# A change to a kernel

A Trainium2 kernel in raw Bass. Each change is traced through the code before it is run; then its result is given, and at the end why.

## The inputs

From the reference program:

~~~python
kernel_name = 'mk_decoder_preln_d2_seqx_r8_58d4a9'
~~~

The reference program's inputs, by name, type and shape:

~~~text
x: float32 [4, 512, 128]
ctx_1024: float32 [4, 32, 128]
fside_BxSxS2_0: float32 [4, 512, 32]
mask_Bx1xS2_ik0: int32 [4, 1, 32]
mask_BxSxS2_ik1: int32 [4, 512, 32]
L0_attn_w_qkv: float32 [128, 384]
L0_attn_wo: float32 [128, 128]
L0_attn_lambda_q1: float32 [8]
L0_attn_lambda_q2: float32 [8]
L0_attn_lambda_k1: float32 [8]
L0_attn_lambda_k2: float32 [8]
L0_attn_norm_w: float32 [16, 8]
L0_ffn_gate_w: float32 [8, 128]
L0_ffn_gate_up_proj: float32 [8, 128, 256]
L0_ffn_down_proj: float32 [8, 128, 128]
L1_attn_Wq: float32 [128, 1024]
L1_attn_Wk: float32 [128, 256]
L1_attn_Wv: float32 [128, 256]
L1_attn_Wo: float32 [1024, 128]
L1_xattn_wq_k: float32 [128, 128]
L1_xattn_wq_b: float32 [128]
L1_xattn_wk_k: float32 [128, 128]
L1_xattn_wk_b: float32 [128]
L1_xattn_wv_k: float32 [128, 128]
L1_xattn_wv_b: float32 [128]
L1_xattn_wo_k: float32 [128, 128]
L1_xattn_wo_b: float32 [128]
L1_ffn_wg_red: float32 [16, 128]
L1_ffn_wg: float32 [8, 16]
L1_ffn_w1: float32 [8, 128, 512]
L1_ffn_b1: float32 [8, 512]
L1_ffn_w2: float32 [8, 512, 128]
L1_ffn_b2: float32 [8, 128]
~~~

## The kernel

This version passes the check below. Parts that the changes do not touch are left out, as marked.

~~~python
from contextlib import ExitStack
import concourse.bass as bass
from concourse import mybir
F32 = mybir.dt.float32
BF16 = mybir.dt.bfloat16
I32 = mybir.dt.int32
ALU = mybir.AluOpType
ACT = mybir.ActivationFunctionType
AX_X = mybir.AxisListType.X
P = 128
B, S, D = 4, 512, 128
SB = S // P
NT = B * SB
KEYS = 32
E = 8
# ... lines 16 to 23 left out
def wait(eng, sem, value):
    if isinstance(value, int) and value <= 0:
        return
    eng.wait_ge(sem, value)
def spread(ap, axis, n):
    ap = ap.unsqueeze(axis)
    shape = list(ap.shape)
    shape[axis] = n
    return ap.broadcast_to(shape)
class Scope:
# ... lines 34 to 40 left out
    def sb(self, name, shape, dt=F32):
        return self.ctx.enter_context(self.nc.sbuf_tensor(f"{self.prefix}_{name}", shape, dt))
    def ps(self, name, shape, dt=F32):
        return self.ctx.enter_context(self.nc.psum_tensor(f"{self.prefix}_{name}", shape, dt))
    def sem(self, name):
        self.sems.append(self.nc.alloc_semaphore(f"{self.prefix}_{name}"))
        return self.sems[-1]
    def block(self):
        return self.ctx.enter_context(self.nc.Block())
class Chain:
    def __init__(self, eng, sem):
        self.eng, self.sem, self.n = eng, sem, 0
    def __call__(self, ins):
        self.n += 1
        ins.then_inc(self.sem, 1)
        self.eng.wait_ge(self.sem, self.n)
class LayerNorm:
    EPS = 1e-5
    def __init__(self, sc, g, psum, rows=None, tag="ln"):
# ... lines 60 to 65 left out
        self.stat, self.aggr, self.eps = sc.sem(tag + "_stat"), sc.sem(tag + "_aggr"), sc.sem(tag + "_eps")
        self.rstd_s, self.norm = sc.sem(tag + "_rstd"), sc.sem(tag + "_norm")
        self.turned, self.xt = sc.sem(tag + "_turned"), sc.sem(tag + "_xt")
    def vector_stats(self, dve, x_ready=None, batches=range(B)):
        for b in batches:
            if x_ready is not None:
                x_ready(dve, b)
            for n in range(SB * b, SB * b + SB):
                dve.bn_stats(self.stats[:, n, :], self.g.X[:, n, :]).then_inc(self.stat, 1)
# ... lines 75 to 84 left out
    def vector_norm(self, dve, batches=range(B)):
        for b in batches:
            dve.wait_ge(self.rstd_s, b + 1)
            for n in range(SB * b, SB * b + SB):
                dve.tensor_scalar(self.rows[:, n, 0:D], self.g.X[:, n, :], self.mv[:, n, 0:1],
                                  self.rstd[:, n:n + 1], ALU.subtract, ALU.mult).then_inc(self.norm, 1)
    def tensor(self, pe, batches=range(B)):
        for b in batches:
            pe.wait_ge(self.norm, SB * (b + 1))
            wait(pe, self.xt, b + 1 - len(self.psum))
            for t in range(SB):
                last = pe.transpose(self.psum[b % len(self.psum)][:, t * P:(t + 1) * P], self.rows[:, SB * b + t, 0:D],
                                    self.g.ident[:, :])
            last.then_inc(self.turned, 1)
    def scalar(self, act, batches=range(B)):
        for b in batches:
            act.wait_ge(self.turned, b + 1)
            act.activation(self.g.XT[:, b * S:(b + 1) * S], self.psum[b % len(self.psum)][:, :], ACT.Copy
                           ).then_inc(self.xt, 1)
    def vector_copy(self, dve, b):
        dve.wait_ge(self.turned, b + 1)
        dve.tensor_copy(self.g.XT[:, b * S:(b + 1) * S], self.psum[b % len(self.psum)][:, :]).then_inc(self.xt, 1)
    def ready(self, eng, b):
        eng.wait_ge(self.xt, b + 1)
FH = 512
FC = FH // P
GD = 16
TILES1 = NT + E - 1
# ... lines 113 to 119 stand in the diff
HD0 = D // H0
HALF = HD0 // 2
QUADS = 8
UNITS = B * QUADS
# ... lines 124 to 127 left out
def stage_project0(nc, g, dram, out):
    with ExitStack() as ctx:
        sc = Scope(nc, ctx, "p0")
# ... lines 131 to 137 left out
        x_in = [sc.sem(f"x_in{b}") for b in range(B)]
        w_in, const, tok0, tok1, qkv, s_hi, s_v, s_rest, s_mid, s_lo = (
            sc.sem(n) for n in ("w_in", "const", "q_padded", "k_padded", "qkv", "hi_done", "v_done", "rest_done", "mid_done",
# ... lines 141 to 143 left out
        small_in, s_small, s_smallc = sc.sem("small_in"), sc.sem("small_turned"), sc.sem("small_copied")
        placed = {n: sc.sem("placed_" + n) for n in ("pool", "act", "act_hi", "dve")}
# ... lines 146 to 158 left out
        def _(sp):
            for b in range(B):
                sp.dma_start(g.X[:, SB * b:SB * b + SB, :],
                             dram["x"][b].rearrange("(t p) d -> p t d", p=P)).then_inc(x_in[b], 16)
            sp.dma_start(wqkv[:, :], dram["L0_attn_w_qkv"]).then_inc(w_in, 16)
            sp.dma_start(ctx_rows[:, :, :], dram["ctx_1024"].rearrange("b k d -> k b d")).then_inc(small_in, 16)
            sp.dma_start(gw[:, :], dram["L0_ffn_gate_w"]).then_inc(small_in, 16)
# ... lines 166 to 168 left out
            for n in ("wk", "wv", "wq", "wo"):
                sp.dma_start(g.c1[n][:, :], dram[f"L1_xattn_{n}_k"]).then_inc(g.c1_in, 16)
            for n in ("bv", "bo"):
                sp.dma_start(g.c1[n][:, :], dram[f"L1_xattn_w{n[1]}_b"].partition_broadcast(P)).then_inc(g.c1_in, 16)
# ... lines 173 to 175 left out
            for dst, name in ((g.c1_mask, "mask_BxSxS2_ik1"), (g.c1_gp, "fside_BxSxS2_0")):
                sp.dma_start(dst[:, :, :], dram[name].rearrange("b (t p) k -> p (b t) k", p=P)).then_inc(g.c1_in, 16)
        @block.gpsimd
        def _(pool):
            pool.memset(g.mhalf[:, :], -0.5).then_inc(const, 1)
            pool.memset(g.ident[:, :], 0.0).then_inc(const, 1)
            pool.wait_ge(const, 2)
            pool.affine_select(out=g.ident[:, :], in_=g.ident[:, :], compare_op=ALU.not_equal, fill=1.0, base=0,
                               pattern=[[-1, P]], channel_multiplier=1).then_inc(const, 1)
            pool.wait_ge(const, 3)
            pool.tensor_copy(g.ident16[:, :], g.ident[:, :]).then_inc(const, 1)
# ... lines 187 to 220 left out
        def _(pe):
# ... lines 222 to 231 left out
            pe.wait_ge(small_in, 32)
            for b in range(B):
                pe.transpose(ln.psum[0][:, KEYS * b:KEYS * b + KEYS], ctx_rows[:, b, :], g.ident[0:KEYS, 0:KEYS])
            pe.transpose(ln.psum[0][:, P:P + E], gw[:, :], g.ident[0:E, 0:E]).then_inc(s_small, 1)
        @block.scalar
        def _(act):
# ... lines 238 to 243 left out
            for n in range(NT):
                k = n % 2
                act.wait_ge(qkv, n + 1)
                act.activation(g.v_tok[:, QUADS * (n // SB):QUADS * (n // SB) + QUADS, n % SB, :],
                               bank[k][:, 2 * D:3 * D].rearrange("p (g w) -> p g w", g=QUADS), ACT.Copy).then_inc(s_v, 1)
# ... lines 249 to 251 left out
                act.activation(hi[:, k, :], bank[k][:, 0:2 * D], ACT.Copy).then_inc(s_hi, 1)
# ... lines 253 to 260 left out
            act.activation(g.ctx_t[:, :], ln.psum[0][:, 0:P], ACT.Copy).then_inc(s_smallc, 1)
            act.activation(g.gwt[:, :], ln.psum[0][:, P:P + E], ACT.Copy).then_inc(s_smallc, 1)
def stage_attention0(nc, g):
    with ExitStack() as ctx:
        sc = Scope(nc, ctx, "a0")
# ... lines 266 to 306 left out
        (lastc, last_ms, last_rt, last_done, nw_in, nws, used, laid, zero, diag_in, mask_in, s_bias, s_y, s_res, s_lg, s_l1, s_nm, s_z, s_e, s_sum, s_r, s_w, s_wt,
         s_o, s_x) = (sc.sem(n) for n in (
# ... lines 309 to 314 left out
        (row_in, row_out, turn_in, turn_out, cut, nm, pv, os_, rl, vgs, comb, pc, vzero, lam_in, lam) = (
            sc.sem(n) for n in (
# ... lines 317 to 320 left out
        SIX = 6
        CHAIN = 9
# ... lines 323 to 357 left out
        def _(sp):
            for n, name in enumerate(("L0_attn_lambda_q1", "L0_attn_lambda_k1", "L0_attn_lambda_q2",
                                      "L0_attn_lambda_k2")):
                sp.dma_start(lamv[:, n, :], g.dram[name].partition_broadcast(P)).then_inc(lam_in, 16)
            for b in range(B):
                sp.dma_start(nw[:, QUADS * b:QUADS * b + QUADS, :, :].rearrange("p g h d -> p (g h) d"),
                             g.dram["L0_attn_norm_w"].partition_broadcast(P)).then_inc(nw_in, 16)
# ... lines 365 to 367 left out
            for t in range(SB):
                sp.dma_start(diag[KEYS * t:KEYS * t + KEYS, :, t, :],
                             g.dram["ctx_1024"].rearrange("b k d -> k b d")).then_inc(diag_in, 16)
            for u in range(2):
                sp.dma_start(g.m0_wgu[u][:, :], g.dram["L0_ffn_gate_up_proj"][u]).then_inc(g.m0_in[u], 16)
                sp.dma_start(g.m0_wdn[u][:, :], g.dram["L0_ffn_down_proj"][u]).then_inc(g.m0_in[u], 16)
# ... lines 374 to 523 left out
        def _(dve):
# ... lines 525 to 581 left out
            def stats2(b):
                dve.wait_ge(s_x, b + 1)
# ... lines 584 to 639 left out
        def _(act):
            act.wait_ge(lam, 2)
            act.activation(lams[:, 2:4], lams[:, 0:2], ACT.Exp).then_inc(lam, 1)
            def copy_acc(i, r):
                act.wait_ge(pv, 4 * (i - 1) + 4 * SIX * r)
                act.activation(o_sb[:, :], acc[:, :], ACT.Copy).then_inc(os_, 1)
            def body(i, r):
                if has_out(i) and not has_turn(i):
                    copy_acc(i, r)
                for what, k in turn_items(i):
# ... lines 650 to 659 left out
                    elif what == "out":
                        wait(act, used, (i - 3) // 2 + SIX // 2 * r)
                        act.activation(o_tok[:, :, :],
                                       turned[n % 3][:, :].rearrange("p (n w) -> p n w", w=32)[:, :, 0:2 * HW],
                                       ACT.Copy).then_inc(turn_out, 1)
                    else:
                        act.activation(q2[i % 2][:, :], turned16[n % 3][:, 0:S], ACT.Copy).then_inc(turn_out, 1)
# ... lines 667 to 670 left out
            def cross_copy(b):
                act.wait_ge(s_w, b + 1)
                act.activation(cwt[:, b, :], turned[2][:, 0:P], ACT.Copy).then_inc(s_wt, 1)
# ... lines 674 to 686 left out
        def _(pool):
# ... lines 688 to 700 left out
            def body(i, r):
                if has_row(i):
# ... lines 703 to 706 left out
                    base = 4 * i + 4 * SIX * r
# ... lines 708 to 713 left out
                    pool.wait_ge(cut, base + 1)
                    pool.tensor_tensor(v[:, :, :, SHIFT], nmax[u][:, :, :], none[:, :, :], ALU.add).then_inc(cut, 1)
                    pool.wait_ge(cut, base + 2)
                    pool.tensor_tensor(left[:, :, :], nmax[u][:, :, :], v[:, :, :, SHIFT],
                                       ALU.subtract).then_inc(cut, 1)
                    pool.wait_ge(cut, base + 3)
                    pool.tensor_tensor(v[:, :, :, SHIFT + 1], left[:, :, :], none[:, :, :], ALU.add).then_inc(cut, 1)
                    pool.wait_ge(cut, base + 4)
                    pool.tensor_tensor(v[:, :, :, SHIFT + 2], left[:, :, :], v[:, :, :, SHIFT + 1],
                                       ALU.subtract).then_inc(nm, 1)
                if has_out(i) and i < N + 1:
                    m = (i - 3) // 2
                    base = 2 + CHAIN * m + CHAIN * SIX // 2 * r
# ... lines 727 to 730 left out
                    pool.wait_ge(pc, base + 1)
                    o = o_tok[:, :, :].rearrange("p n (u w) -> p n u w", w=HW)[:, :, :, 0:HD0]
                    pool.tensor_tensor(o_n[:, :, :, :], o, spread(rsum[:, :, :], 3, HD0), ALU.mult).then_inc(used, 1)
# ... lines 734 to 746 left out
                if has_norm(i) and i < N + 2:
                    m = (i - 4) // 2
                    base = 2 + CHAIN * m + CHAIN * SIX // 2 * r
                    pairs = both[:, :, :, :, :].rearrange("p h t u d -> p (h t u) d")
                    pool.wait_ge(pc, base + 2)
                    pool.tensor_tensor(sq[:, :, :], pairs, pairs, ALU.mult).then_inc(pc, 1)
                    pool.wait_ge(pc, base + 3)
                    pool.tensor_tensor(sq4[:, :, :], sq[:, :, 0:4], sq[:, :, 4:8], ALU.add).then_inc(pc, 1)
                    pool.wait_ge(pc, base + 4)
                    pool.tensor_tensor(sq2[:, :, :], sq4[:, :, 0:2], sq4[:, :, 2:4], ALU.add).then_inc(pc, 1)
                    pool.wait_ge(pc, base + 5)
                    pool.tensor_tensor(ms[:, :], sq2[:, :, 0], sq2[:, :, 1], ALU.add).then_inc(pc, 1)
                    pool.wait_ge(pc, base + 6)
                    pool.tensor_tensor(ms[:, :], ms[:, :], eps8[:, :], ALU.add).then_inc(pc, 1)
                    pool.wait_ge(pc, base + 7)
                    pool.tensor_tensor(rms[:, :], ms[:, :], g.mhalf[:, 0:4 * SB], ALU.pow).then_inc(pc, 1)
                    pool.wait_ge(pc, base + 8)
                    pool.tensor_tensor(pairs, pairs, spread(rms[:, :], 2, HD0), ALU.mult).then_inc(pc, 1)
                    pool.wait_ge(pc, base + 9)
# ... lines 766 to 778 left out
class Router:
    def __init__(self, sc, g):
# ... lines 781 to 787 left out
        self.logit_s, self.shifted, self.exp, self.chain, self.done = (
            sc.sem(n) for n in ("rt_logits", "rt_shifted", "rt_exp", "rt_chain", "rt_done"))
# ... lines 790 to 792 left out
    def softmax(self, dve, link, logits):
        dve.wait_ge(self.logit_s, 1)
        link(dve.tensor_reduce(self.v[:, :], logits, AX_X, ALU.max, negate=True))
        dve.tensor_tensor(self.p[:, :, :], logits, spread(self.v[:, :], 2, E), ALU.add).then_inc(self.shifted, 1)
# ... lines 797 to 806 left out
    def top2(self, dve, logits, eps):
# ... lines 808 to 816 left out
        for last in (False, True):
# ... lines 818 to 820 left out
            if not last:
                link(dve.tensor_tensor(self.p[:, :, :], self.p[:, :, :], spread(self.v[:, :], 2, E), ALU.mult))
        dve.tensor_tensor(self.route[:, :, :].rearrange("p e n -> p n e"), self.p[:, :, :],
                          spread(self.v[:, :], 2, E), ALU.mult).then_inc(self.done, 1)
    def top1(self, dve, logits):
# ... lines 826 to 828 left out
        dve.tensor_tensor(self.route[:, :, :].rearrange("p e n -> p n e"), self.pick[0][:, :, :],
                          spread(self.score[:, :], 2, E), ALU.mult).then_inc(self.done, 1)
def stage_mixture0(nc, g):
    with ExitStack() as ctx:
        sc = Scope(nc, ctx, "m0")
        route_ps = sc.ps("route_logits", [P, 512])
        rt = Router(sc, g)
        gate = [sc.ps(f"gate{i}", [P, S]) for i in range(2)]
        up = [sc.ps(f"up{i}", [P, S]) for i in range(2)]
        down = [sc.ps(f"down{i}", [P, SB, D]) for i in range(2)]
        wgu, wdn, w_in = g.m0_wgu, g.m0_wdn, g.m0_in
# ... lines 840 to 847 stand in the diff
        T = E * B
        def run(eng, body):
            body(0, True)
            with eng.Fori(1, E // 2) as r:
                body(r, False)
        @block.sync
        def _(sp):
            def body(r, first):
                for u in range(2):
# ... lines 857 to 860 left out
                    sp.dma_start(wgu[u][:, :], g.dram["L0_ffn_gate_up_proj"][e]).then_inc(w_in[u], 16)
                    sp.dma_start(wdn[u][:, :], g.dram["L0_ffn_down_proj"][e]).then_inc(w_in[u], 16)
            run(sp, body)
        @block.tensor
        def _(pe):
# ... lines 866 to 870 left out
            def down_of(t, u):
                pe.wait_ge(s_h, t + 1)
                wait(pe, s_x, t - 1)
# ... lines 874 to 908 left out
        def _(dve):
            def add(t, e, u):
                dve.wait_ge(s_dn, t + 1)
                for i in range(SB):
                    n = SB * (u % B) + i
                    x = g.X[:, n, :]
                    last = dve.scalar_tensor_tensor(out=x, in0=down[u % 2][:, i, :], scalar=rt.route[:, e, n:n + 1],
                                                    in1=x, op0=ALU.mult, op1=ALU.add)
                last.then_inc(s_x, 1)
# ... lines 918 to 930 left out
            add(T - 1, E - 1, 2 * B - 1)
        @block.gpsimd
        def _(pool):
            pool.memset(blank[:, :, :], 0.0).then_inc(blank_s, 1)
            pool.dma_start(g.m1_wgr[:, :], g.dram["L1_ffn_wg_red"]).then_inc(small_in, 16)
# ... lines 936 to 943 stand in the diff
                    pool.wait_ge(blank_d, 16 * k)
                pool.iota(blank[:, :, D], pattern=[[1, BLANK // P]], base=NT * P + k * BLANK,
                          channel_multiplier=BLANK // P, allow_small_or_imprecise_dtypes=True).then_inc(blank_s, 1)
# ... lines 947 to 961 stand in the diff
                      allow_small_or_imprecise_dtypes=True).then_inc(hm, 1)
            pool.iota(g.m1_which[:, :], pattern=[[1, E]], base=0, channel_multiplier=0,
                      allow_small_or_imprecise_dtypes=True).then_inc(hm, 1)
            pool.iota(g.m1_cnt[:, :], pattern=[[REGION, E]], base=0, channel_multiplier=0,
# ... lines 966 to 976 stand in the diff
UNITS1 = B * HKV
PAIRS = GROUP // 2
ITEMS = PAIRS * SB
BLOCKS = (0, 1, 2, 3)
def stage_attention1(nc, g):
    with ExitStack() as ctx:
        sc = Scope(nc, ctx, "a1")
        score = [sc.ps(f"score{i}", [P, 2, S]) for i in range(2)]
        turn = [sc.ps(f"turn{i}", [P, S]) for i in range(2)]
        acc = sc.ps("acc", [P, S])
        misc = sc.ps("misc", [P, S])
        ln = LayerNorm(sc, g, turn)
        LAG, RING = 3, 4
# ... lines 990 to 995 left out
        k_s = [sc.sb(f"k_s{i}", [P, S]) for i in range(2)]
        q_s = [[sc.sb(f"q_s{i}{j}", [P, S]) for j in range(PAIRS)] for i in range(2)]
        prob = [sc.sb(f"prob{i}", [P, 2, S]) for i in range(RING)]
        pt = [[sc.sb(f"pt{i}{j}", [P, SB, S]) for j in range(2)] for i in range(PAIRS)]
        ct = [sc.sb(f"ct{i}", [P, S]) for i in range(PAIRS)]
# ... lines 1001 to 1004 left out
        w_q_in = [sc.sem(f"wq_in{i}") for i in range(2)]
        copied = [sc.sem(f"turn_copied{j}") for j in range(2)]
        (wv_in, wo_in, cz, v_mm, v_ev, vcp, pj, pje, s_s, mx, ex, ri, scl, tps, pvs, cte, ys, ye) = (
            sc.sem(n) for n in (
# ... lines 1009 to 1031 left out
        def _(sp):
            def load(i, r):
                h = (i + 2 * r) % HKV
                sp.dma_start(wq[i % 2][:, :], g.dram["L1_attn_Wq"].rearrange("d (h w) -> h d w", h=HKV)[h]).then_inc(
# ... lines 1036 to 1039 left out
            sp.dma_start(wv[:, :], g.dram["L1_attn_Wv"]).then_inc(wv_in, 16)
            load(0, 0)
            load(1, 0)
            sp.dma_start(wo[:, :, :], g.dram["L1_attn_Wo"].rearrange("(a w) d -> w a d", w=P)).then_inc(wo_in, 16)
            for e in range(0, E, 2):
                sp.dma_start(g.m1_w2[:, e:e + 2, :, :],
                             g.dram["L1_ffn_w2"][e:e + 2].rearrange("e (f p) d -> p e f d", p=P)).then_inc(g.m1_in, 16)
# ... lines 1047 to 1054 left out
        def _(pool):
            pool.memset(causal[:, :], 0.0).then_inc(cz, 1)
            pool.wait_ge(cz, 1)
            pool.affine_select(out=causal[:, :], in_=causal[:, :], compare_op=ALU.is_ge, fill=-1e30, base=0,
                               pattern=[[-1, P]], channel_multiplier=1).then_inc(cz, 1)
            ln.gpsimd(pool)
            pool.wait_ge(v_ev, NT)
            def body(i, r):
                if has_unit(i):
                    wait(pool, pvs, PAIRS * (i - 1) + 2 * PAIRS * r)
                    pool.tensor_copy(v_s[i % 2][:, :, :], vals[:, i + 2 * r, :, :]).then_inc(vcp, 1)
                    for it in range(ITEMS):
# ... lines 1067 to 1069 left out
                        pool.tensor_tensor(pr, pr, spread(rinv[:, t % RING, :], 2, width), ALU.mult).then_inc(scl, 1)
            run(pool, body)
        @block.tensor
        def _(pe):
# ... lines 1074 to 1137 left out
            def body(i, r):
                for it in range(ITEMS):
                    if has_unit(i):
                        scores_of(i, r, it)
                    back, it2 = unit_of(i, it - LAG)
# ... lines 1143 to 1165 left out
        def _(act):
            ln.scalar(act)
            for n in range(NT):
                act.wait_ge(v_mm, n + 1)
                act.activation(vals[:, HKV * (n // SB):HKV * (n // SB) + HKV, n % SB, :],
                               score[n // 2 % 2][:, n % 2, 0:HKV * HD1].rearrange("p (h d) -> p h d", h=HKV),
                               ACT.Copy).then_inc(v_ev, 1)
            def copy_projection(i, r, which):
                act.wait_ge(pj, 3 * i + which + 1 + 6 * r)
                if which == 0:
                    act.activation(k_s[i % 2][:, :], misc[:, :], ACT.Copy, scale=float(HD1) ** -0.5).then_inc(pje, 1)
                else:
                    act.activation(q_s[i % 2][which - 1][:, :], misc[:, :], ACT.Copy).then_inc(pje, 1)
# ... lines 1179 to 1187 left out
            def copy_turn(i, r, it, j):
# ... lines 1189 to 1191 left out
                act.activation(pt[p][j][:, 0:sb + 1, sb * P:(sb + 1) * P],
                               turn[j][:, 0:(sb + 1) * P].rearrange("p (a s) -> p a s", s=P),
                               ACT.Copy).then_inc(copied[j], 1)
            def copy_context(i, r, p):
                act.wait_ge(pvs, PAIRS * i + p + 1 + 2 * PAIRS * r)
                wait(act, ys, i + 2 * r)
                act.activation(ct[p][:, :], acc[:, :], ACT.Copy).then_inc(cte, 1)
            def body(i, r):
                for it in range(ITEMS):
                    back, it2 = unit_of(i, it - LAG)
# ... lines 1202 to 1219 left out
        def _(dve):
# ... lines 1221 to 1238 left out
            def body(i, r):
                for it in range(ITEMS):
                    if has_unit(i):
                        max_of(i, r, it)
                    back, it2 = unit_of(i, it - 1)
                    if has_unit(back) and back >= 0:
                        invert(back, r, it2)
                    back, it2 = unit_of(i, it - LAG)
# ... lines 1247 to 1264 left out
def stage_cross1_mixture1(nc, g, out):
    with ExitStack() as ctx:
        sc = Scope(nc, ctx, "c1")
# ... lines 1268 to 1273 left out
        hmask = sc.sb("hmask", [P, H2])
# ... lines 1275 to 1285 left out
        on = [sc.sb(f"on{i}", [P, SB, D]) for i in range(2)]
        ot = [sc.sb(f"ot{i}", [P, S]) for i in range(2)]
        (hm, vz, s_bias, c4, s_kt, s_ktc, s_kd, s_v, s_vd, s_q, s_qc, s_lg, s_l1, s_nm, s_z, s_e, s_sum,
         s_r, s_w, s_wt, s_wtc, s_o, s_on, s_ot, s_otc, s_y, s_x, s_xb) = (sc.sem(n) for n in (
# ... lines 1290 to 1293 left out
        xe, wg_n, cnt = g.m1_xe, g.m1_wg, g.m1_cnt
# ... lines 1295 to 1301 left out
        down = [tail[:, :], flat[5]]
        route_t, bias_ps = flat[5], [proj[:, :], flat[0]]
# ... lines 1304 to 1312 left out
        pick16 = sc.sb("pick16", [P, NT, E], BF16)
        rts = sc.sb("rts", [P, NT, E])
        rtt = sc.sb("rtt", [P, P])
# ... lines 1316 to 1326 left out
        eid_i = sc.sb("eid_i", [P, TILES1], I32)
# ... lines 1328 to 1330 left out
        b1s = sc.sb("b1s", [P, TILES1, FC])
        w1 = [sc.sb(f"w1{i}", [P, FH]) for i in range(3)]
        xs = sc.sb("xs", [P, TILES1, ROW1])
        token = sc.sb("token", [P, TILES1], I32)
# ... lines 1335 to 1343 stand in the diff
        (prep, wn, wnd, prep_c, r_logit, r_shift, r_exp, s_pick, s_rank, chain, s_pos, s_rts, s_rtt, s_rttc, s_bo, s_bx,
         s_map, s_b1, scat, s_id, s_xp, s_xc, s_w1, s_up, s_h, s_dn, s_ys, s_fin, stored) = (sc.sem(n) for n in (
             "prepared", "norm_pool", "norm", "prep_copied", "route_logits", "route_shifted", "route_exp", "picked",
# ... lines 1347 to 1352 stand in the diff
        def width(p): return PASSES[p][1] - PASSES[p][0]
        def span(p): return slice(*PASSES[p])
        STATS, NORM, TURN, PROJ = {1: 2, 5: 3}, {2: 2, 6: 3}, {0: 1, 3: 2, 7: 3}, {1: 1, 4: 2, 8: 3}
        def batch(s): return s // SB
# ... lines 1357 to 1359 left out
        def _(sp):
            sp.wait_ge(s_map, 2)
            sp.wait_ge(scat, 16 * NT)
            for t in range(T):
                first = sp.value_load(row_i[0:1, t:t + 1], min_val=0, max_val=SLOTS1 - P)
# ... lines 1365 to 1377 stand in the diff
            pool.wait_ge(hm, 1)
            pool.affine_select(out=hmask[:, :], in_=hmask[:, :], compare_op=ALU.is_ge, fill=0.0, base=0,
                               pattern=[[-HD2, H2]], channel_multiplier=1).then_inc(hm, 1)
            pool.wait_ge(hm, 2)
            pool.affine_select(out=hmask[:, :], in_=hmask[:, :], compare_op=ALU.is_ge, fill=0.0, base=HD2 - 1,
                               pattern=[[HD2, H2]], channel_multiplier=-1).then_inc(hm, 1)
# ... lines 1384 to 1387 left out
            for step in range(STEPS):
                s = step
                if has(s):
                    pool.wait_ge(s_nm, s + 1)
                    pool.tensor_tensor(w[s % 3][:, :, :], w[s % 3][:, :, :], spread(nmax[:, s % 3, :], 2, KEYS),
                                       ALU.add).then_inc(s_z, 1)
                s = step - 1
                if has(s):
                    pool.wait_ge(s_e, s + 1)
                    wait(pool, s_wt, s - 1)
                    pool.tensor_tensor(wg[s % 2][:, :, :], w[s % 3][:, :, :], spread(g.c1_gp[:, s, :], 1, H2),
# ... lines 1399 to 1401 left out
                if step % SB == 0 and 1 <= step // SB <= B:
                    b = step // SB - 1
                    pool.wait_ge(ln.norm, SB * (b + 1))
                    x = g.X[:, SB * b:SB * b + SB, :]
                    pool.tensor_tensor(x, x, spread(g.c1["bo"][:, :], 1, SB), ALU.add).then_inc(s_xb, 1)
                if step == 4:
                    pool.wait_ge(wnd, 3)
                    pool.tensor_tensor(wnorm[:, 2:3], wnorm[:, 0:1], wnorm[:, 1:2], ALU.pow).then_inc(wn, 1)
                if step in (10, 14):
# ... lines 1411 to 1416 stand in the diff
            ln2.gpsimd(pool, (2,))
            scatter(0, 0, SB)
            ln2.gpsimd(pool, (3,))
            scatter(0, SB, 2 * SB)
# ... lines 1421 to 1430 stand in the diff
                wait(pe, s_qc, b)
                ln.tensor(pe, (b,))
            def project(b):
                ln.ready(pe, b)
                pe.matmul(proj[:, :], g.c1["wq"][:, :], g.XT[:, b * S:(b + 1) * S], start=True, stop=True).then_inc(s_q, 1)
# ... lines 1436 to 1452 left out
            def rank_of(p):
                pe.wait_ge(s_pick, p + 1)
                n0, w = PASSES[p][0], width(p)
                pe.matmul(rank_ps[p][:, 0:w, :], g.m1_below[:, :], pick16[:, span(p), :], start=True, stop=False,
# ... lines 1457 to 1472 left out
            for step in range(STEPS):
# ... lines 1474 to 1499 left out
                if closes(s):
                    b = batch(s)
                    pe.wait_ge(s_on, b + 1)
                    wait(pe, s_x, b)
# ... lines 1504 to 1514 left out
                if step == 9:
                    pe.wait_ge(s_qc, B)
                    pe.wait_ge(wnd, 6)
                    pe.transpose(proj[:, 0:E * FC], g.m1_b1r[:, :], g.ident[0:E * FC, 0:E * FC]).then_inc(prep, 1)
                    pe.transpose(proj[0:GD, P:P + E], wgu[:, :], g.ident[0:E, 0:E]).then_inc(prep, 1)
# ... lines 1520 to 1532 left out
                if step == 20:
                    route_logits(1, (2,))
            ln2.tensor(pe, (3,))
# ... lines 1536 to 1550 stand in the diff
                pe.transpose(xps[t % 2][:, 0:P], xs[:, t, 0:D], g.ident[:, :]).then_inc(s_xp, 1)
            def up_of(t):
                pe.wait_ge(s_w1, t + 1)
                pe.wait_ge(s_xc, t + 1)
                wait(pe, s_h, FC * (t - 1))
                for f in range(FC):
                    last = pe.matmul(up[t % 2][:, f, :], w1[t % 3][:, f * P:(f + 1) * P], xst[t % 2][:, :],
                                     start=True, stop=True)
                last.then_inc(s_up, 1)
            def down_of(t):
                wait(pe, s_ys, t - 1)
                e = pe.value_load(eid_i[0:1, t:t + 1], min_val=0, max_val=E - 1)
                for f in range(FC):
                    pe.wait_ge(s_h, FC * t + f + 1)
                    last = pe.matmul(down[t % 2][:, 0:D], hid[t % 2][:, f, :],
                                     g.m1_w2[:, bass.ds(e, 1), f, :].rearrange("p o d -> p (o d)"),
# ... lines 1567 to 1571 left out
            for t in range(T):
                if t + 1 < T:
# ... lines 1574 to 1576 left out
                    down_of(t - 1)
            down_of(T - 1)
        @block.scalar
        def _(act):
# ... lines 1581 to 1586 stand in the diff
            act.wait_ge(g.c1_in, 16 * C1_LOADS)
            act.wait_ge(s_kt, 1)
            act.activation(kt[:, :, :].rearrange("p b k -> p (b k)"),
                           logits[0][:, 0:4, :].rearrange("p h k -> p (h k)"), ACT.Identity,
# ... lines 1591 to 1593 left out
            for step in range(STEPS):
# ... lines 1595 to 1599 left out
                if has(s):
                    act.wait_ge(s_wt, s + 1)
                    wait(act, s_o, s - 1)
                    act.activation(wt[s % 2][:, :, :], turn[s % 2][:, :, :], ACT.Copy).then_inc(s_wtc, 1)
# ... lines 1604 to 1606 left out
                    act.activation(w[s % 3][:, :, :], w[s % 3][:, :, :], ACT.Exp).then_inc(s_e, 1)
                s = step - 4
                if closes(s):
                    b = batch(s)
# ... lines 1611 to 1616 stand in the diff
                    act.activation(wgut[:, :], proj[0:GD, P:P + E], ACT.Copy).then_inc(prep_c, 1)
                if step == 10:
                    act.wait_ge(prep, 3)
                    act.activation(wge[:, :], proj[:, 2 * P:2 * P + E], ACT.Copy).then_inc(prep_c, 1)
                if step == 12:
                    ln2.scalar(act, (0,))
                if step == 16:
                    ln2.scalar(act, (1,))
                if step == 17:
                    exp_of(0)
# ... lines 1627 to 1637 stand in the diff
                act.wait_ge(s_up, t + 1)
                for f in range(FC):
                    act.activation(hid[t % 2][:, f, :], up[t % 2][:, f, :], ACT.Gelu, bias=b1s[:, t, f:f + 1]
                                   ).then_inc(s_h, 1)
        @block.vector
        def _(dve):
            dve.memset(ones8[:, :], 1.0).then_inc(wnd, 1)
            dve.memset(wnorm[:, 1:2], 0.5).then_inc(wnd, 1)
            dve.tensor_copy(ctx4[:, :, :, :], spread(g.ctx_t[:, :].rearrange("p (b k) -> p b k", k=KEYS), 2, 4)
# ... lines 1647 to 1651 left out
            dve.wait_ge(hm, 3)
            def place_keys(b):
                dve.tensor_tensor(kd[:, b, :, :], spread(kt[:, b, :], 1, H2), spread(hmask[:, :], 2, KEYS), ALU.mult
# ... lines 1655 to 1667 left out
            def choose(p):
# ... lines 1669 to 1671 left out
                dve.tensor_tensor(rp[:, span(p), :], logit, spread(rv[:, span(p)], 2, E), ALU.add).then_inc(r_shift, 1)
            def pick(p):
# ... lines 1674 to 1682 left out
                dve.tensor_tensor(pick16[:, n, :], top, spread(rv[:, n], 2, E), ALU.is_equal).then_inc(s_pick, 1)
            def place_rows(p):
# ... lines 1685 to 1690 left out
                dve.tensor_copy(pos_i[:, n], pos[:, n]).then_inc(s_pos, 1)
            dve.wait_ge(s_bias, 1)
            for step in range(STEPS):
# ... lines 1694 to 1738 left out
                if closes(s):
# ... lines 1740 to 1743 left out
                    dve.tensor_tensor(x, x, tail[:, :].rearrange("p (t d) -> p t d", d=D), ALU.add).then_inc(s_x, 1)
                    dve.wait_ge(s_x, b + 1)
# ... lines 1746 to 1771 left out
            link(dve.tensor_tensor(past[:, :, :], spread(tend[:, :], 1, T), spread(g.m1_nth[:, :], 2, E), ALU.is_le))
            link(dve.reduce_sum(eid[:, :], past[:, :, :], AX_X))
            link(dve.tensor_scalar(eid[:, :], eid[:, :], float(E - 1), None, ALU.min))
            dve.tensor_copy(eid_i[:, :], eid[:, :]).then_inc(s_map, 1)
            link(dve.tensor_tensor(past[:, :, :], spread(g.m1_which[:, :], 1, T), spread(eid[:, :], 2, E), ALU.is_equal))
            link(dve.tensor_tensor(shift_e[:, :], tiles[:, :], tend[:, :], ALU.subtract))
            link(dve.scalar_tensor_tensor(out=shift_e[:, :], in0=g.m1_which[:, :], scalar=float(NT), in1=shift_e[:, :],
                                          op0=ALU.mult, op1=ALU.add))
            link(dve.tensor_tensor(moved[:, :, :], past[:, :, :], spread(shift_e[:, :], 1, T), ALU.mult))
            link(dve.reduce_sum(row[:, :], moved[:, :, :], AX_X))
# ... lines 1782 to 1832 stand in the diff
        g = Globals()
        g.dram = dram
        g.X = sc.sb("X", [P, NT, D])
        g.XN = sc.sb("XN", [P, NT, D])
        g.XT = sc.sb("XT", [P, B * S])
        g.ident = sc.sb("ident", [P, P])
# ... lines 1839 to 1846 left out
        g.m0_in = [sc.sem(f"m0_in{i}") for i in range(2)]
        g.weights = {"wo0": (g.wo0[:, :], dram["L0_attn_wo"])}
        g.w_in = {name: sc.sem("in_" + name) for name in g.weights}
        g.m1_in = sc.sem("m1_in")
# ... lines 1851 to 1854 left out
        g.c1_in = sc.sem("c1_in")
        with ExitStack() as ctx0:
            s0 = Scope(nc, ctx0, "t")
            g.v_tok = s0.sb("v_tok", [P, UNITS, SB, 2 * HD0])
            with ExitStack() as ctx1:
# ... lines 1860 to 1862 left out
                stage_project0(nc, g, dram, out)
                stage_attention0(nc, g)
        with ExitStack() as ctx2:
            s2 = Scope(nc, ctx2, "m")
            g.m1_w2 = s2.sb("m1_w2", [P, E, FC, D])
            g.m1_w1 = s2.sb("m1_w1", [P, E, FH])
# ... lines 1869 to 1875 stand in the diff
            g.m1_which = s2.sb("m1_which", [P, E])
# ... lines 1877 to 1883 stand in the diff
def kernel(**inputs):
    import numpy as _np
    import concourse.bacc as _bacc
    from concourse.bass_utils import run_bass_kernel_spmd as _run
    nc = _bacc.Bacc("TRN2", target_bir_lowering=False, num_devices=1)
    arrays, dram = {}, {}
    for name in INPUTS:
        a = _np.ascontiguousarray(inputs[name])
        arrays[name] = a
        dram[name] = nc.dram_tensor(name, a.shape, mybir.dt.from_np(a.dtype), kind="ExternalInput").ap()
    out = nc.dram_tensor("out", (B, S, D), F32, kind="ExternalOutput").ap()
    decoder(nc, dram, out)
    r = _run(nc, [arrays], core_ids=[0])
    return r.results[0]["out"]
~~~

## The check

Each version is built for the chip and then run in the instruction-level simulator with its race detector on. The run must end, and the outputs must be finite and agree with the reference within bounds. A version can fail by a data race, a semaphore race, a deadlock, NaN or inf, wrong values, a read of memory that it has not written, or a refusal by the build. The simulator fills memory that was never written with NaN and refuses most reads of bytes that still belong to an earlier tile. The race detector takes semaphore waits and drains, with what follows from them, as order. Queue order serves between TensorE's matmuls and transposes, except in the row-tile case below; on another engine it does not order a compute instruction's write after an earlier compute instruction's read, whatever the distance. It also counts as data races, when nothing orders them, two engines on one PSUM bank and 32-partition quadrant, reads included; two matmuls from different row tiles of one tiling mode into one bank and quadrant; and two Pool instructions in which different Q7 cores both read or both write the same 16 partitions, the cores being counted from each operand's start partition. A wait on an engine's compute instruction covers its earlier compute instructions. Most reads of SBUF or PSUM bytes last written under another tensor's name are refused, padding included.

## Change 1, to the kernel above

~~~diff
--- before.py
+++ after.py
@@ -113,7 +113,8 @@
 REGION = NT * P
 SLOTS1 = (E - 1) * REGION + TILES1 * P
 BLANK = SLOTS1 // 9
-ROW1 = D + 2
+RES1 = D + 2
+ROW1 = RES1 + D
 class Globals:
     pass
 H0 = 16
@@ -840,8 +841,6 @@
         silu = [sc.sb(f"silu{i}", [P, S]) for i in range(2)]
         hid = [sc.sb(f"hid{i}", [P, S]) for i in range(2)]
         blank = sc.sb("blank", [P, BLANK // P, ROW1])
-        b2r = sc.sb("b2r", [P, D])
-        hmask = sc.sb("hmask", [P, NT])
         s_gu, s_silu, s_h, s_dn, s_x = (sc.sem(n) for n in ("gate_up", "silu", "hidden", "down", "residual"))
         small_in, blank_s, blank_d, hm = (sc.sem(n) for n in ("small_in", "blank_set", "slots_blank", "constants"))
         block = sc.block()
@@ -936,8 +935,9 @@
             pool.dma_start(g.m1_wg[:, :], g.dram["L1_ffn_wg"]).then_inc(small_in, 16)
             pool.dma_start(g.m1_b1r[:, :], g.dram["L1_ffn_b1"].rearrange("e (f p) -> (e f) p", p=P)
                            ).then_inc(small_in, 16)
-            for n in range(NT):
-                pool.dma_start(b2r[n * E:(n + 1) * E, :], g.dram["L1_ffn_b2"]).then_inc(small_in, 16)
+            pool.dma_start(g.m1_b2[:, :, :].rearrange("p e d -> p (e d)"),
+                           g.dram["L1_ffn_b2"].rearrange("e d -> (e d)").unsqueeze(0).broadcast_to([P, E * D])
+                           ).then_inc(small_in, 16)
             pool.wait_ge(blank_s, 1)
             for k in range(SLOTS1 // BLANK):
                 if k:
@@ -947,15 +947,8 @@
                 pool.wait_ge(blank_s, k + 2)
                 pool.dma_start(g.m1_xs_d[k * BLANK:(k + 1) * BLANK, :].rearrange("(p a) d -> p a d", p=P),
                                blank[:, :, :]).then_inc(blank_d, 16)
-            pool.memset(hmask[:, :], 1.0).then_inc(hm, 1)
+            pool.memset(g.m1_ones16[:, :], 1.0).then_inc(hm, 1)
             pool.wait_ge(hm, 1)
-            pool.affine_select(out=hmask[:, :], in_=hmask[:, :], compare_op=ALU.is_ge, fill=0.0, base=0,
-                               pattern=[[-E, NT]], channel_multiplier=1).then_inc(hm, 1)
-            pool.wait_ge(hm, 2)
-            pool.affine_select(out=hmask[:, :], in_=hmask[:, :], compare_op=ALU.is_ge, fill=0.0, base=E - 1,
-                               pattern=[[E, NT]], channel_multiplier=-1).then_inc(hm, 1)
-            pool.memset(g.m1_ones16[:, :], 1.0).then_inc(hm, 1)
-            pool.wait_ge(hm, 4)
             pool.affine_select(out=g.m1_below[:, :], in_=g.m1_ones16[:, :], compare_op=ALU.is_ge, fill=0.0, base=-1,
                                pattern=[[1, P]], channel_multiplier=-1).then_inc(hm, 1)
             pool.iota(g.m1_nth[:, :], pattern=[[1, TILES1]], base=0, channel_multiplier=0,
@@ -966,11 +959,8 @@
                       allow_small_or_imprecise_dtypes=True).then_inc(hm, 1)
             pool.iota(g.m1_xe[:, :, D], pattern=[[P, NT]], base=0, channel_multiplier=1,
                       allow_small_or_imprecise_dtypes=True).then_inc(hm, 1)
-            pool.wait_ge(small_in, 16 * (3 + NT))
-            pool.wait_ge(hm, 9)
-            pool.tensor_tensor(g.m1_b2d[:, :, :], spread(b2r[:, :], 1, NT), spread(hmask[:, :], 2, D),
-                               ALU.mult).then_inc(hm, 1)
-            pool.wait_ge(hm, 10)
+            pool.wait_ge(small_in, 16 * 4)
+            pool.wait_ge(hm, 6)
             pool.wait_ge(blank_d, 16 * (SLOTS1 // BLANK))
 HQ, HKV, HD1 = 16, 4, 64
 GROUP = HQ // HKV
@@ -1335,9 +1325,9 @@
         xst = [sc.sb(f"xst{i}", [P, P]) for i in range(2)]
         hid = [sc.sb(f"hid{i}", [P, FC, P]) for i in range(2)]
         ysb = sc.sb("ysb", [P, 4, D])
-        yg = sc.sb("yg", [P, NT, D])
+        b2s = sc.sb("b2s", [P, 2, D])
         warm = sc.sb("warm", [P, 1])
-        xs_d, y_d = g.m1_xs_d, g.m1_y_d
+        xs_d, out_rows = g.m1_xs_d, out.rearrange("b s d -> (b s) d")
         xs_in = [sc.sem(f"xs_in{t}") for t in range(TILES1)]
         back = [sc.sem(f"back{b}") for b in range(B)]
         y_out = [sc.sem(f"y_out{i}") for i in range(4)]
@@ -1347,6 +1337,7 @@
              "ranked", "rank_chain", "position", "route_token", "route_turned", "route_copied", "bias_out",
              "bias_placed", "tile_map", "tile_bias", "scattered", "slot_token", "x_turned", "x_copied", "w1_copied",
              "up", "hidden", "down", "y_scaled", "final", "stored"))
+        s_b2, s_res = sc.sem("bias_row"), sc.sem("residual_row")
         T = TILES1
         block = sc.block()
         STEPS = NT + 7
@@ -1365,13 +1356,6 @@
                 sp.dma_start(xs[:, t, :], xs_d[bass.ds(first, P), :]).then_inc(xs_in[t], 16)
             for i in range(4):
                 sp.wait_ge(y_out[i], 16 * len(range(i, T, 4)))
-            for b in range(B):
-                sp.dma_start(yg[:, SB * b:SB * b + SB, :],
-                             y_d[S * b:S * (b + 1), :].rearrange("(t p) d -> p t d", p=P)).then_inc(back[b], 16)
-            for b in range(B):
-                sp.wait_ge(s_fin, b + 1)
-                sp.dma_start(out[b].rearrange("(t p) d -> p t d", p=P), g.X[:, SB * b:SB * b + SB, :]).then_inc(stored, 16)
-            sp.wait_ge(stored, 16 * B)
         @block.gpsimd
         def _(pool):
             pool.memset(hmask[:, :], float(HD2) ** -0.5).then_inc(hm, 1)
@@ -1411,6 +1395,7 @@
                     ln2.gpsimd(pool, (step // SB - 2,))
             def scatter(p, n0, n1):
                 pool.wait_ge(s_pos, p + 1)
+                pool.wait_ge(s_res, n1 // SB)
                 for n in range(n0, n1):
                     pool.indirect_dma_start(out=xs_d, out_offset=bass.IndirectOffsetOnAxis(ap=pos_i[:, n:n + 1], axis=0),
                                             in_=xe[:, n, :], in_offset=None).then_inc(scat, 16)
@@ -1421,10 +1406,12 @@
             scatter(1, *PASSES[1])
             scatter(2, *PASSES[2])
             for t in range(T):
-                pool.wait_ge(s_id, t + 1)
+                pool.wait_ge(s_id, t // 2 + 1)
                 pool.wait_ge(s_ys, t + 1)
-                pool.indirect_dma_start(out=y_d, out_offset=bass.IndirectOffsetOnAxis(ap=token[:, t:t + 1], axis=0),
-                                        in_=ysb[:, t % 4, :], in_offset=None).then_inc(y_out[t % 4], 16)
+                pool.indirect_dma_start(out=out_rows,
+                                        out_offset=bass.IndirectOffsetOnAxis(ap=token[:, t:t + 1], axis=0),
+                                        in_=ysb[:, t % 4, :], in_offset=None, bounds_check=NT * P - 1,
+                                        oob_is_err=False).then_inc(y_out[t % 4], 16)
         @block.tensor
         def _(pe):
             def turn_rows(b):
@@ -1536,15 +1523,6 @@
             route_logits(2, (3,))
             rank_of(1)
             rank_of(2)
-            pe.wait_ge(s_rts, 1)
-            pe.wait_ge(s_x, B)
-            pe.transpose(route_t[:, 0:P], rts[:, :, :].rearrange("p n e -> p (n e)"), g.ident[:, :]).then_inc(s_rtt, 1)
-            pe.wait_ge(s_rttc, 1)
-            pe.wait_ge(s_pos, 3)
-            for b in range(B):
-                wait(pe, s_bx, b - 1)
-                pe.matmul(bias_ps[b % 2], rtt[:, :], g.m1_b2d[:, SB * b:SB * b + SB, :].rearrange("p n d -> p (n d)"),
-                          start=True, stop=True).then_inc(s_bo, 1)
             def turn_of(t):
                 pe.wait_ge(xs_in[t], 16)
                 wait(pe, s_xc, t - 1)
@@ -1581,6 +1559,9 @@
             def copy_q(b):
                 act.wait_ge(s_q, b + 1)
                 act.activation(qt[:, b, :], proj[:, :], ACT.Identity, bias=g.c1_bqk[:, 0:1]).then_inc(s_qc, 1)
+            def keep_rows(b):
+                act.wait_ge(s_x, b + 1)
+                act.activation(xe[:, SB * b:SB * b + SB, RES1:ROW1], g.X[:, SB * b:SB * b + SB, :], ACT.Copy).then_inc(s_res, 1)
             def exp_of(p):
                 act.wait_ge(r_shift, p + 1)
                 act.activation(rp[:, span(p), :], rp[:, span(p), :], ACT.Exp).then_inc(r_exp, 1)
@@ -1611,6 +1592,8 @@
                     act.wait_ge(s_ot, b + 1)
                     wait(act, s_y, b - 1)
                     act.activation(ot[b % 2][:, :], tail[:, :], ACT.Copy).then_inc(s_otc, 1)
+                if step in (10, 14, 18):
+                    keep_rows(step // SB - 2)
                 if step == 9:
                     act.wait_ge(prep, 2)
                     act.activation(b1t[:, :, :].rearrange("p e f -> p (e f)"), proj[:, 0:E * FC], ACT.Copy).then_inc(prep_c, 1)
@@ -1627,11 +1610,10 @@
                 if step == 19:
                     ln2.scalar(act, (2,))
             exp_of(1)
+            keep_rows(3)
             ln2.scalar(act, (3,))
             exp_of(2)
             act.activation(warm[:, :], g.mhalf[:, 0:1], ACT.Gelu)
-            act.wait_ge(s_rtt, 1)
-            act.activation(rtt[:, :], route_t[:, 0:P], ACT.Copy).then_inc(s_rttc, 1)
             act.wait_ge(s_b1, 2)
             for t in range(T):
                 wait(act, s_dn, t - 1)
@@ -1782,51 +1764,50 @@
             link(dve.tensor_tensor(row[:, :], row[:, :], g.m1_nth[:, :], ALU.add))
             link(dve.tensor_scalar(row[:, :], row[:, :], float(P), None, ALU.mult))
             dve.tensor_copy(row_i[:, :], row[:, :]).then_inc(s_map, 1)
-            dve.tensor_tensor(rts[:, :, :], pick16[:, :, :], spread(xe[:, :, D + 1], 2, E), ALU.mult).then_inc(s_rts, 1)
             dve.wait_ge(prep_c, 3)
             for f in range(FC):
                 last = dve.tensor_tensor(b1w[:, :, f, :], past[:, :, :], spread(b1t[:, :, f], 1, T), ALU.mult)
             last.then_inc(s_b1, 1)
             dve.wait_ge(s_b1, 1)
             dve.reduce_sum(b1s[:, :, :], b1w[:, :, :, :], AX_X).then_inc(s_b1, 1)
+            expert = {}
             def copy_w1(t):
                 if t == 0:
                     dve.wait_ge(g.m1_in, 16 * E)
                 wait(dve, s_up, t - 2)
-                e = dve.value_load(eid_i[0:1, t:t + 1], min_val=0, max_val=E - 1)
-                dve.tensor_copy(w1[t % 3][:, :], g.m1_w1[:, bass.ds(e, 1), :].rearrange("p o h -> p (o h)")
+                expert[t] = dve.value_load(eid_i[0:1, t:t + 1], min_val=0, max_val=E - 1)
+                dve.tensor_copy(w1[t % 3][:, :], g.m1_w1[:, bass.ds(expert[t], 1), :].rearrange("p o h -> p (o h)")
                                 ).then_inc(s_w1, 1)
             def copy_x(t):
                 dve.wait_ge(s_xp, t + 1)
                 wait(dve, s_up, t - 1)
                 dve.tensor_copy(xst[t % 2][:, :], xps[t % 2][:, 0:P]).then_inc(s_xc, 1)
             def copy_y(t):
-                dve.tensor_copy(token[:, t:t + 1], xs[:, t, D:D + 1]).then_inc(s_id, 1)
+                dve.scalar_tensor_tensor(out=b2s[:, t % 2, :], in0=g.m1_b2[:, bass.ds(expert[t], 1), :].rearrange("p o d -> p (o d)"),
+                                         scalar=xs[:, t, D + 1:D + 2], in1=xs[:, t, RES1:ROW1], op0=ALU.mult,
+                                         op1=ALU.add).then_inc(s_b2, 1)
                 dve.wait_ge(s_dn, t + 1)
+                dve.wait_ge(s_b2, t + 1)
                 if t >= 4:
                     dve.wait_ge(y_out[t % 4], 16 * (t // 4))
-                dve.tensor_scalar(ysb[:, t % 4, :], down[t % 2][:, 0:D], xs[:, t, D + 1:D + 2], None, ALU.mult
-                                  ).then_inc(s_ys, 1)
+                dve.scalar_tensor_tensor(out=ysb[:, t % 4, :], in0=down[t % 2][:, 0:D], scalar=xs[:, t, D + 1:D + 2],
+                                         in1=b2s[:, t % 2, :], op0=ALU.mult, op1=ALU.add).then_inc(s_ys, 1)
             dve.wait_ge(s_map, 1)
             copy_w1(0)
             copy_w1(1)
-            for b in range(B):
-                dve.wait_ge(s_bo, b + 1)
-                x = g.X[:, SB * b:SB * b + SB, :]
-                dve.tensor_tensor(x, x, bias_ps[b % 2].rearrange("p (n d) -> p n d", d=D), ALU.add).then_inc(s_bx, 1)
             for t in range(T):
                 if t >= 2:
                     copy_w1(t)
                 copy_x(t)
+                if t % 2 == 1 or t == T - 1:
+                    t0 = t // 2 * 2
+                    for q in range(t0, t + 1):
+                        dve.wait_ge(xs_in[q], 16)
+                    dve.tensor_copy(token[:, t0:t + 1], xs[:, t0:t + 1, D]).then_inc(s_id, 1)
                 if t >= 2:
                     copy_y(t - 2)
             copy_y(T - 2)
             copy_y(T - 1)
-            dve.wait_ge(s_bx, B)
-            for b in range(B):
-                dve.wait_ge(back[b], 16)
-                x = g.X[:, SB * b:SB * b + SB, :]
-                dve.tensor_tensor(x, x, yg[:, SB * b:SB * b + SB, :], ALU.add).then_inc(s_fin, 1)
 def decoder(nc, dram, out, stages=6):
     with ExitStack() as ctx:
         sc = Scope(nc, ctx, "g")
@@ -1869,7 +1850,7 @@
             g.m1_wgr = s2.sb("m1_wgr", [GD, D])
             g.m1_wg = s2.sb("m1_wg", [E, GD])
             g.m1_b1r = s2.sb("m1_b1r", [E * FC, P])
-            g.m1_b2d = s2.sb("m1_b2d", [P, NT, D])
+            g.m1_b2 = s2.sb("m1_b2", [P, E, D])
             g.m1_ones16 = s2.sb("m1_ones16", [P, P], BF16)
             g.m1_below = s2.sb("m1_below", [P, P], BF16)
             g.m1_nth = s2.sb("m1_nth", [P, TILES1])
@@ -1877,7 +1858,6 @@
             g.m1_cnt = s2.sb("m1_cnt", [P, E])
             g.m1_xe = s2.sb("m1_xe", [P, NT, ROW1])
             g.m1_xs_d = nc.dram_tensor("xs_sorted", (SLOTS1, ROW1), F32).ap()
-            g.m1_y_d = nc.dram_tensor("y_tokens", (NT * P + SLOTS1, D), F32).ap()
             for stage in (stage_mixture0, stage_attention1):
                 stage(nc, g)
             stage_cross1_mixture1(nc, g, out)
~~~

### Trace

1. Hunks in order.
 - Constants: `ROW1` goes from 130 to 258, `RES1` = 130.
 - Mixture0: `b2r` and `hmask` go. One broadcast DMA fills `g.m1_b2`. The `hm` and `small_in` totals change.
 - Last stage: `yg` gives way to `b2s`, and `y_d` to `out_rows`. Semaphores `s_b2` and `s_res` are new.
 - SP: the read-back of `yg` and the store of X go.
 - Pool: `scatter` gains an `s_res` wait. The final scatter goes to `out_rows` with a bounds check, under `t // 2 + 1` on `s_id`.
 - PE: the route transpose and the four bias matmuls go, with their waits.
 - ACT: `keep_rows` is new and the `rtt` copy goes.
 - DVE: `rts`, the bias adds and the final adds go. `expert[t]`, paired token copies and two `scalar_tensor_tensor` in `copy_y` come.
 - Globals: `m1_b2d` becomes `m1_b2` and `m1_y_d` goes.

2. Counts in mixture0. `small_in` has four DMAs (`m1_wgr`, `m1_wg`, `m1_b1r`, `m1_b2`), so 64 = `16 * 4`. `hm`: the old wait of 9 covered hmask memset, two selects, ones16, below, nth, which, cnt and xe. Without the three hmask instructions it is 6. `m1_below` reads `m1_ones16` after `hm` ≥ 1. Both totals agree. The `m1_b2` source is `[P, 1024]` with step 0 on the partition axis, the destination `[P, 1024]`. A source may repeat.

3. Blank slots. SLOTS1 = 7·2048 + 23·128 = 17280, BLANK = 1920, 15 rows per partition. `blank` is memset over all 258 columns, so residual and weight columns of unused slots are 0, and column D holds 2048 + k·1920 + …, always at least 2048. No NaN enters from an unused slot.

4. Who writes each column of `xe` before `scatter` reads `xe[:, n, :]`? Column D comes from the iota in mixture0 under the same name. The normalized columns and D+1 were already read before the change, under `s_pos`. Columns 130:258 come from `keep_rows`. `scatter(0, 0, SB)` waits `s_res` 1, the next 2, then `n1 // SB` for the later passes. The `PASSES` bounds are left out, but `route_logits(1, (2,))`, `route_logits(2, (3,))` and `scatter(0, SB, 2 * SB)` point to 8, 12 and 16, hence 3 and 4. Those are the `s_res` values of their batches.

5. Does `keep_rows(b)` read the final X? It waits `s_x` ≥ b+1, set by the DVE add `x + tail`. The only earlier writer is Pool's `bo` add, whose `s_xb` exists for the DVE; the DVE lines taking it are left out. After `s_x` the DVE once added the bias and `yg` to X; both are gone. No later printed write of these rows remains.

6. Can `keep_rows` close a cycle? Step 10 gives b = 0, 14 gives 1, 18 gives 2. Batch 0 closes at s = 3; ACT copies `ot` at step 7, before its wait at step 10. Pool also stops at step 10 in `ln2.gpsimd` for batch 0, which comes after that `s_x`, and before stopping it has issued `s_z` for step 10 and the work for s = 9. So batch 0's residual cannot need Pool beyond step 10. On ACT the printed exponent of step 10 stands before `keep_rows`. Batch 2 (s = 11) has its `ot` at step 15, before 18; batch 3 (s = 15) at step 19, before `keep_rows(3)` after the loop. Some DVE and PE step lines are left out. The printed part shows no cycle.

7. PE lost `s_x` ≥ B, `s_rttc` and `s_pos` ≥ 3. Do `xps`, `up` and `down` overwrite banks still being read? `turn_of` begins with `xs_in[t]`. SP issues that load after `scat` ≥ 256; the last scatter waited `s_pos` 3 and `s_res` 4, and `s_res` 4 follows `s_x` 4. So DVE reads of `tail` and of rank results are behind `xs_in`. ACT reads of LayerNorm banks for batch 3 precede `exp_of(2)`, which precedes the last `s_pos`. `up_of` waits `s_xc` and `down_of` waits `s_h`, both later. The removed waits are covered transitively.

8. DVE token pairs. At t = 1 it waits `xs_in[0]` and `xs_in[1]`, copies two tokens, `s_id` = 1. At t = 3, 2. At t = 21, 11. At t = 22 (= T−1) t0 = 22, one column, `s_id` = 12. Pool at t = 22 wants 22 // 2 + 1 = 12; at t = 21, 11. Equal. SP loads all 23 tiles without waiting on the DVE, so waiting on an odd tile early makes no cycle. At t = 2, `copy_y(0)` reads `xs[:, 0, …]` after the wait at t = 1; at t = 3, `copy_y(1)` likewise; `copy_y(22)` follows the wait at 22.

9. `b2s` has two slots. The read after write is covered by `dve.wait_ge(s_b2, t + 1)`. The write after read is the sharper question: `copy_y(2)` writes slot 0, read by the `ysb` instruction of `copy_y(0)`, and queue order does not count on the DVE. Between them `copy_y(1)` issues its `b2s` write after that `ysb` instruction and waits `s_b2` ≥ 2. A wait on an engine's compute instruction covers its earlier compute instructions, so `ysb` of tile 0 is finished. The same holds for every t. For `down`, PE waits `s_ys` ≥ t−1 before rewriting the bank of t−2. For `ysb`, slot t % 4 is freed by `y_out` ≥ 16·(t // 4): t = 4 wants 16, t = 22 wants 80, with five earlier uses (2, 6, 10, 14, 18).

10. Operand legality. The first `scalar_tensor_tensor` has two SBUF inputs and an SBUF scalar, all at partition 0, which the Trainium skill's VectorE page asks for (same quadrant). The second has one PSUM input, `down`, and one SBUF input; the PSUM page allows one from PSUM. `expert[t]` is loaded on the same engine and used two iterations later, about three alive at once. Each `value_load` makes its own value.

11. Arithmetic. `b2s` = b2[e]·w + residual, `ysb` = down·w + `b2s`. The old sum was X + w·b2 + w·down. Equal. `m1_b2` holds every expert on all partitions and the tile has one expert.

12. Output. Each token has one slot (one picked expert), so 2048 distinct rows of `out_rows` are written. Unused slots carry ids ≥ 2048, over `bounds_check` 2047, and `oob_is_err=False` drops them. Surplus tiles run on in expert 7's 23-tile region, all unused. The scatters in flight hit disjoint rows. SP waits 16·6 for i = 0, 1, 2 and 16·5 for i = 3, 23 tiles in all, so the kernel ends after the stores. The Trainium skill does not say what a scatter with every row dropped does to its semaphore.

13. Space. Last stage: `xe` +8192, `xs` +11776, `m1_b2` −4096, `yg` to `b2s` −7168, net +8704. Mixture0: +4096 global, `blank` +7680, −576. Attention1: +4096. Totals cannot be formed, as many allocations are left out; the printed large ones sum well below 208 KiB.

14. Weighing. No fault was met. The riskiest new access is the reuse of `b2s[:, t % 2, :]`, closed by `dve.wait_ge(s_b2, t + 1)` of the tile between; next is the PE's lost waits, closed by `pe.wait_ge(xs_in[t], 16)`. What remains is unseen space and dropped-row behaviour. The forecast is a pass.

Verdict before the run: it passes the check (chance of passing: 80 in 100).

### Result

The version passed the check. It also gave the right result on a Trainium2 chip.

## Why change 1 passed

A near version failed with a data race:

~~~text
RaceCondition: Single-core race (core 0)
WRITE(c1_token) without proper synchronization with prior op READ(c1_token) that updates c1_y_out2 to 80, but this WRITE only waited on c1_y_out2 >= 64.
Prior Instruction I-9632 :  PL DMACopy out=[dt.float32@out_set:[[128, 2048], [1, 128]]] in=[dt.float32@c1_ysb_set+256:[[512, 128], [1, 128]], dt.int32@c1_token_set+18:[[23, 128], [1, 1]], R[Pool_val_2047_9630]] queue=qPoolDynamic mode=Copy oob_is_err=False cce_op=AluOpType.bypass single_packet=False ant_dge_precooked=False  update:S[c1_y_out2]+=16
[cut]
~~~

From that version to this one:

~~~diff
--- before.py
+++ after.py
@@ -1407,5 +1407,5 @@
             scatter(2, *PASSES[2])
             for t in range(T):
-                pool.wait_ge(s_id, (t + 2) // 4 + 1)
+                pool.wait_ge(s_id, t // 2 + 1)
                 pool.wait_ge(s_ys, t + 1)
                 pool.indirect_dma_start(out=out_rows,
@@ -1800,10 +1800,9 @@
                     copy_w1(t)
                 copy_x(t)
-                if t % 4 == 1 or t == T - 1:
-                    t0 = t // 4 * 4 - 2
-                    for q in range(max(t0, 0), t + 1 if t == T - 1 else t0 + 4):
+                if t % 2 == 1 or t == T - 1:
+                    t0 = t // 2 * 2
+                    for q in range(t0, t + 1):
                         dve.wait_ge(xs_in[q], 16)
-                    last_t = T if t == T - 1 else t0 + 4
-                    dve.tensor_copy(token[:, max(t0, 0):last_t], xs[:, max(t0, 0):last_t, D]).then_inc(s_id, 1)
+                    dve.tensor_copy(token[:, t0:t + 1], xs[:, t0:t + 1, D]).then_inc(s_id, 1)
                 if t >= 2:
                     copy_y(t - 2)
~~~

A column of `token` must not be written again after Pool may have issued the scatter that reads it through `token[:, t:t + 1]` and before the wait in `copy_y(t + 4)`, because no earlier wait holds a later DVE write of it back. The passing code keeps this with `t0 = t // 2 * 2` and the slice `t0:t + 1`. At t = 21 it writes columns 20 and 21, and at t = 22 only column 22, since T = 23 leaves a single tile over.

The near version writes `token[:, max(t0, 0):last_t]` with `t0 = t // 4 * 4 - 2`. At t = 21 that is 18:22. At t = 22, t0 is again 18 and `last_t` is T, so columns 18 to 22 are written and 18 to 21 a second time. The message names this pair: a write of `c1_token` against the read at `c1_token_set+18`, whose DMA raises `c1_y_out2` to 80.

The DVE had waited only for 64, from `copy_y(18)`: 16 · (18 // 4). The wait for 80 is in `copy_y(22)`, after the copy.

The rule, shown by the message, is that a compute write must be ordered after the completion of the DMA that reads the bytes, here by a wait for its count. The passing slices never overlap, so no such wait is needed. The `s_id` counts fit in both versions: 7 at t = 22 in the near one, 12 here.

The trace in hindsight. The forecast was right. Step 8 came closest: it found that t = 22 writes one column and matched `s_id`, but did not ask whether a later copy rewrites columns that a scatter still reads. Step 9 closes `b2s`, `down` and `ysb` correctly.

Step 5 says "The only earlier writer is Pool's `bo` add"; `g.X` was also written by the first stage's loads and by mixture0's `scalar_tensor_tensor`. Its conclusion stands. Step 8 says that SP loads all 23 tiles without waiting on the DVE; `sp.wait_ge(s_map, 2)` waits for the DVE once before the loads, but no load waits on the DVE's tile loop, so there is still no cycle.

Steps 4, 6 and 7 rested on left-out lines: the `PASSES` bounds, some step lines and the bank lists. Step 12 left dropped-row semaphores open and step 13 space; the build and both runs settle them for this version.

To carry over. When copies into a buffer read by asynchronous DMAs are grouped, write out each group's column range, the last short group included, and check that no column is rewritten without a wait on the completion of the DMA that reads it.
